# A change to a kernel

A Trainium2 kernel in raw Bass. Each change is traced through the code before it is run; then its result is given, and at the end why.

## The inputs

The reference program's inputs, by name, type and shape:

~~~text
L0_attn_src: float32 [4, 1024, 128]
L0_attn_ln1_g: float32 [128]
L0_attn_ln1_b: float32 [128]
L0_attn_ln2_g: float32 [128]
L0_attn_ln2_b: float32 [128]
L0_attn_W1: float32 [128, 512]
L0_attn_b1: float32 [512]
L0_attn_W2: float32 [512, 128]
L0_attn_b2: float32 [128]
L0_ffn_gate_w: float32 [8, 128]
L0_ffn_w1: float32 [8, 512, 128]
L0_ffn_b1: float32 [8, 512]
L0_ffn_w2: float32 [8, 128, 512]
L0_ffn_b2: float32 [8, 128]
L0_ffn_sw1: float32 [512, 128]
L0_ffn_sb1: float32 [512]
L0_ffn_sw2: float32 [128, 512]
L0_ffn_sb2: float32 [128]
L0_c: float32 [4, 128]
L0_wmod: float32 [128, 768]
~~~

## The kernel

This version passes the check below. Parts that the changes do not touch are left out, as marked.

~~~python
from contextlib import ExitStack
import concourse.bass as bass
from concourse import mybir
F32 = mybir.dt.float32
F16 = mybir.dt.float16
BF16 = mybir.dt.bfloat16
I32 = mybir.dt.int32
ALU = mybir.AluOpType
ACT = mybir.ActivationFunctionType
AX = mybir.AxisListType
P = 128
D = 128
F = 512
B = 4
S = 1024
NT = 32
NU = 8
NX = 9
EPS = 1e-5
BIG = -1e9
KB = S + 64
CAP = NT * P + P
ROW = D + 2
NTL = 2 * NT + 7
class Queue:
    def __init__(self, engine, sem):
        self.e, self.sem, self.n, self.seen = engine, sem, 0, {}
    def sig(self, ins):
        self.n += 1
        ins.then_inc(self.sem, 1)
        return (self.sem, self.n)
    def wait(self, *tokens):
        for t in tokens:
            if t is None:
                continue
            sem, v = t
            if self.seen.get(sem, 0) < v:
                self.e.wait_ge(sem, v)
                self.seen[sem] = v
class Stream:
    def __init__(self, sem):
        self.sem, self.n = sem, 0
    def start(self, q, out, in_):
        self.n += 16
        q.e.dma_start(out, in_).then_inc(self.sem, 16)
        return (self.sem, self.n)
def adaln_block_kernel(nc, src, c_t, wmod, ln1_g, ln1_b, ln2_g, ln2_b, aw1, ab1, aw2, ab2,
                       gate_t, w1_t, b1_t, w2_t, b2_r, out):
    ctx = ExitStack()
    with ctx:
        def sb(name, shape, dt=F32, stack=ctx):
            return stack.enter_context(nc.sbuf_tensor(name, shape, dt))
        def sem(name):
            return ctx.enter_context(nc.semaphore(name))
        pe = Queue(nc.tensor, sem("s_pe"))
        dv = Queue(nc.vector, sem("s_dv"))
        ac = Queue(nc.scalar, sem("s_ac"))
        po = Queue(nc.gpsimd, sem("s_po"))
        sp = Queue(nc.sync, sem("s_sp"))
        V, A, T, G = nc.vector, nc.scalar, nc.tensor, nc.gpsimd
        X = sb("X", [P, NT, D])
        H = sb("H", [P, NT, D])
        MOD = sb("MOD", [P, B, 7, D])
        SA, CA1, GA, SB, CB1, GB, BA = range(7)
# ... lines 65 to 79 left out
        NSTG = 2
# ... lines 81 to 83 left out
        idb = sb("idb", [P, P], BF16)
        i2 = sb("i2", [64, 32], F16)
        qm3 = sb("qm3", [96, 3, 4])
        qmask = sb("qmask", [96, 4])
# ... lines 88 to 91 left out
        NSC = 16
# ... lines 93 to 95 left out
        PAY = sb("PAY", [P, 2, 4, 2, ROW], I32)
        RT = sb("RT", [P, 2, 4, 5, 8])
        OO = sb("OO", [P, 2, 2, 4, 8])
        MB = sb("MB", [P, 2, 4, 8], BF16)
        gs = sb("gs", [P, 2, 4, 4])
        gs8 = sb("gs8", [P, 2, 8])
        SLF = sb("SLF", [P, 2, 2, 4])
        SL = sb("SL", [P, 2, 2, 4], I32)
        CAR = sb("CAR", [P, 8])
        CARB = sb("CARB", [P, 8], BF16)
        TOK = sb("TOK", [P, NT, 2], I32)
        codes = sb("codes", [P, 8])
        eoff = sb("eoff", [P, 8])
        lower = sb("lower", [P, P], BF16)
        onesb = sb("onesb", [P, P], BF16)
        xh = sb("xh", [P, 2, F], F16)
        xl = sb("xl", [P, 2, F], F16)
        r32 = sb("r32", [P, 2, F])
        hidden = [(sb("rh0", [P, 4, F], F16), sb("rl0", [P, 4, F], F16), r32)]
        ps = [ctx.enter_context(nc.psum_tensor(f"ps{i}", [P, 512], F32)) for i in range(8)]
        SM = ps[0:2]
        ST = ps[2:4]
        MISC = ps[4:8]
        tg = sb("tg", [P, 2, D])
        misc0 = ExitStack()
        ct = sb("ct", [P, 4], F32, misc0)
        sT = sb("sT", [P, 4], F32, misc0)
        sE = sb("sE", [P, 4], F32, misc0)
        sBc = sb("sBc", [P, 4, P], F32, misc0)
        wm = sb("wm", [P, 768], F32, misc0)
        b2row = sb("b2row", [1, NX + 1, D], F32, misc0)
        misc0.close()
        att = ExitStack()
        QB = sb("QB", [P, 4, 4, 8, 128], F16, att)
        KS = sb("KS", [P, 4, 2, KB], F16, att)
        QS = sb("QS", [96, 4, F], F16, att)
        PT = sb("PT", [P, 2, 2, F], F32, att)
        VP = sb("VP", [P, 2, 16, 32], F32, att)
        OS = sb("OS", [P, 2, 2, 2, 64], F32, att)
# ... lines 135 to 141 left out
        def bc(v):
            return v.unsqueeze(1).broadcast_to([P, 4, D])
        def unit(t, u):
            return t[:, 4 * u:4 * u + 4, :]
        d_x = [Stream(sem(f"d_x{u}")) for u in range(NU)]
        d_c = Stream(sem("d_c"))
        d_r = Stream(sem("d_r"))
        d_a = Stream(sem("d_a"))
        d_st = [Stream(sem(f"d_st{i}")) for i in range(NSTG)]
        d_k = [Stream(sem(f"d_k{u}")) for u in range(NU)]
        d_h = [Stream(sem(f"d_h{u}")) for u in range(NU)]
        d_m = [Stream(sem(f"d_m{u}")) for u in range(2 * NU)]
        scr = nc.dram_tensor("scr_heads", (NU, 2, P, F), F16, kind="Internal").ap()
        rows_d = nc.dram_tensor("scr_rows", (8 * CAP + P, ROW), I32, kind="Internal").ap()
        back_d = nc.dram_tensor("scr_back", (2 * NT * P, D), F32, kind="Internal").ap()
# ... lines 157 to 175 left out
        def select(tile, cond, fill, base, pattern, cm, *after):
            po.wait(*after)
            return po.sig(G.affine_select(out=tile, in_=tile, compare_op=cond, fill=fill, base=base,
                                          pattern=pattern, channel_multiplier=cm))
        def diag(t, base=0, before=None):
            z = before or po.sig(G.memset(t, 0.0))
            return select(t, ALU.not_equal, 1.0, base, [[-1, t.shape[-1]]], 1, z)
        k_c = {}
        k_c["id"] = diag(ident[:])
        def constants_a(_):
            z = po.sig(G.memset(qm3[:], 1.0))
            z = select(qm3[:], ALU.is_ge, 0.0, 0, [[-32, 3], [-8, 4]], 1, z)
            k_c["qm"] = select(qm3[:], ALU.is_ge, 0.0, 7, [[32, 3], [8, 4]], -1, z)
            z = po.sig(G.memset(d32[:], 0.0))
            k_c["d32"] = select(d32[:], ALU.not_equal, 1.0, 0, [[0, 4], [-1, 32]], 1, z)
            z = po.sig(G.memset(smm[:], 0.0))
            z = select(smm[:], ALU.is_ge, BIG, 0, [[0, 3], [1, 96]], -1, z)
            z = select(smm[:], ALU.is_ge, BIG, 64, [[0, 3], [-1, 96]], 1, z)
            z = select(smm[:, 1], ALU.is_ge, BIG, -32, [[1, 96]], 0, z)
            k_c["smm"] = select(smm[:, 2], ALU.is_ge, BIG, 63, [[-1, 96]], 0, z)
# ... lines 196 to 224 left out
        def rows_b2(_):
            po.wait(k_a)
            z = po.sig(G.tensor_copy(b2h[:], b2row[:]))
            po.wait(z)
            k_c["b2"] = po.sig(G.tensor_tensor(b2l[:], b2row[:], b2h[:], ALU.subtract))
# ... lines 230 to 245 left out
        ring_free = [None] * len(MISC)
        ring_idle = list(range(len(MISC)))
        def take():
            i = ring_idle.pop(0)
            pe.wait(ring_free[i])
            return i, MISC[i]
        def give(i, token):
            ring_free[i] = token
            ring_idle.append(i)
        k_mod = {}
        def silu(_):
            ac.wait(k_ct)
            k = ac.sig(A.activation(sE[:], ct[:], ACT.Exp, scale=-1.0))
            dv.wait(k)
            k = dv.sig(V.tensor_scalar(sE[:], sE[:], 1.0, None, ALU.add))
            dv.wait(k)
            k = dv.sig(V.reciprocal(sE[:], sE[:]))
            dv.wait(k)
            k = dv.sig(V.tensor_tensor(sT[:], ct[:], sE[:], ALU.mult))
            dv.wait(k)
            k_mod["s"] = dv.sig(V.tensor_copy(sBc[:], sT[:].unsqueeze(2).broadcast_to([P, 4, P])))
        def modulate(b):
            for hlf in range(2):
                i, bank = take()
                pe.wait(k_mod["s"], k_wm)
                k = pe.sig(T.matmul(bank[:, 0:384], sBc[:, b, :], wm[:, 384 * hlf:384 * hlf + 384],
                                    start=True, stop=True))
                dv.wait(k)
                z = dv.sig(V.tensor_copy(MOD[:, b, 3 * hlf:3 * hlf + 3, :],
                                         bank[:, 0:384].rearrange("p (a d) -> p a d", d=D)))
                give(i, z)
            dv.wait(z)
            for j in (CA1, CB1):
                k_mod[b] = dv.sig(V.tensor_scalar(MOD[:, b, j, :], MOD[:, b, j, :], 1.0, None, ALU.add))
        def gates(b):
            dv.wait(k_rows)
            for j in (GA, GB):
                g = MOD[:, b, j, :]
                z = dv.sig(V.tensor_scalar(tg[:, 0, :], g, 0.0, 2.0, ALU.is_ge, ALU.mult))
                z = dv.sig(V.scalar_tensor_tensor(tg[:, 1, :], g, -1.0, g, ALU.mult, ALU.max))
                dv.wait(z)
                z = dv.sig(V.tensor_scalar(tg[:, 1, :], tg[:, 1, :], 0.25, None, ALU.max))
                dv.wait(z)
                z = dv.sig(V.scalar_tensor_tensor(g, tg[:, 0, :], -1.0, tg[:, 1, :], ALU.add, ALU.mult))
                dv.wait(z)
            z = dv.sig(V.tensor_tensor(MOD[:, b, BA, :], MOD[:, b, GA, :], rows[:, 3, :], ALU.mult))
            k_mod["g", b] = dv.sig(V.tensor_tensor(MOD[:, b, GA, :], MOD[:, b, GA, :], rows[:, 2, :], ALU.mult))
        pieces = [(aw1, a1h[:], a1l[:]), (aw2.rearrange("(j p) d -> p j d", p=P), a2h[:], a2l[:])]
        for e in list(range(NX)):
            pieces.append((w1_t[:, e * F:(e + 1) * F], w1h[:, e, :], w1l[:, e, :]))
            pieces.append((w2_t[:, e * F:(e + 1) * F].rearrange("p (j d) -> p j d", d=D), w2c[:, e, :, 0, :], w2c[:, e, :, 1, :]))
        k_w = {}
        stg_free = {}
        k_st = {}
        def load_piece(n):
            w, hi, _ = pieces[n]
            i = n % NSTG
            sp.wait(stg_free.get(i))
            s = stg[:, i, :]
            if len(hi.shape) == 3:
                s = s.rearrange("p (j d) -> p j d", d=D)
            k_st[n] = d_st[i].start(sp, s, w)
        def split_piece(n):
            _, hi, lo = pieces[n]
            s = stg[:, n % NSTG, :]
            if len(hi.shape) == 3:
                s = s.rearrange("p (j d) -> p j d", d=D)
            ac.wait(k_st[n])
            k = ac.sig(A.activation(hi, s, ACT.Copy))
            po.wait(k, k_st[n])
            k_w[n] = stg_free[n % NSTG] = po.sig(G.tensor_tensor(lo, s, hi, ALU.subtract))
        def ln_stats(n, view, after):
            n %= NSC
# ... lines 319 to 341 left out
            return z
        def ln_apply(n, out, view, k_rstd, scale, shift, last=None):
            n %= NSC
            last = out if last is None else last
# ... lines 346 to 360 left out
        qb_free = {}
        k_hres = {}
        def transposed(view, hi, after, free):
            i, bank = take()
            pe.wait(k_c["id"], *after)
            for j in range(4):
                k = T.transpose(bank[:, 128 * j:128 * j + 128], view[:, j, :], ident[:])
            k = pe.sig(k)
            ac.wait(k, *free)
            return i, ac.sig(A.activation(hi, bank[:], ACT.Copy))
        def remainder(held, hi, lo, *free):
            i, kh = held
            dv.wait(kh, *free)
            k = dv.sig(V.tensor_tensor(lo, MISC[i][:], hi, ALU.subtract))
            give(i, k)
            return k
        ln1_r = {}
        ln1_h = {}
        def ln1_a(u):
            ln1_r[u] = ln_stats(u, unit(X, u), [k_x[u]])
        def ln1_b(u):
            b = u // 2
            dv.wait(k_mod[b])
            k_hres[u] = ln_apply(u, unit(H, u), unit(X, u), ln1_r[u], MOD[:, b, CA1, :], MOD[:, b, SA, :])
        def residual(u):
            b = u // 2
            po.wait(k_hres[u], k_mod["g", b])
            k_xb[u] = po.sig(G.tensor_tensor(unit(X, u), unit(X, u), bc(MOD[:, b, BA, :]), ALU.add))
        def ln1_c(u):
            ln1_h[u] = transposed(unit(H, u), hTh[:, u % 2, :], [k_hres[u]], [hT_sent.get(u - 2)])
        def ln1_d(u):
            b, i = u // 2, u % 2
            k = remainder(ln1_h[u], hTh[:, i, :], hTl[:, i, :], hT_sent.get(u - 2))
            sp.wait(k)
            d_h[u].start(sp, scr[u, 0], hTh[:, i, :])
            k = hT_sent[u] = d_h[u].start(sp, scr[u, 1], hTl[:, i, :])
            sp.wait(k, qs_free[0], ks_free.get(b - 2))
            off = 32 + F * (u % 2)
            part = [scr[u, hl].rearrange("(g r) n -> r g n", r=32) for hl in range(2)]
# ... lines 400 to 405 left out
        ks_free = {}
        def queries(n):
            u = n // 2
            dv.wait(k_K[u], k_c["qmask"], qb_free.get(n - 4), k_c["b2"])
            q = QS[:, :, 256 * (n % 2):256 * (n % 2) + 256].rearrange("p g (c q) -> p g c q", q=32)
            for h in range(4):
                z = dv.sig(V.tensor_scalar(QB[0:96, n % 4, :, :, 32 * h:32 * h + 32], q, qmask[:, h:h + 1], None,
                                           ALU.mult))
            k_qb[n] = z
            if n % 2:
                qs_free[0] = z
        sm_free = [None, None]
        k_mx = {}
        mx_free = {}
        def smax(n, c):
            i = c % 2
            u = n // 2
            cb = 8 * (n % 4) + c
            v = 1 if cb == 0 else 2 if cb == 31 else 0
            pe.wait(sm_free[i], k_qb[n], k_c["smm"], k_c["d32"], k_c["halo"])
            if cb == 15:
                pe.wait(k_K[u + 1])
            T.matmul(SM[i][:, 0:384].rearrange("p (g k) -> p g k", g=4), d32[:].rearrange("p h q -> p (h q)"),
                     smm[:, v].unsqueeze(1).broadcast_to([32, 4, 96]), start=True, stop=False, skip_group_check=True)
            for g in range(4):
                k = T.matmul(SM[i][:, 96 * g:96 * g + 96], QB[0:96, n % 4, g, c, :],
                             KS[0:96, g, (u // 2) % 2, 32 * cb:32 * cb + 96], start=False, stop=(g == 3),
                             skip_group_check=True)
            k_sm[n, c] = sm_free[i] = pe.sig(k)
        k_sm = {}
        def smax_reduce(n, c):
            i = c % 2
            dv.wait(k_sm[n, c], mx_free.get(n - 2))
            sm_free[i] = k_mx[n] = dv.sig(V.tensor_reduce(
                mx[:, n % 2, c, :], SM[i][:, 0:384].rearrange("p (g k) -> p g k", g=4), AX.X, ALU.max))
        k_m = {}
        nm_free = [None]
        nmT_free = [None]
        nm_k = {}
        nm_held = {}
        def maxima_a(n):
            dv.wait(k_mx[n], nm_free[0])
            mx_free[n] = nm_k[n] = dv.sig(V.tensor_scalar(nm[:], mx[:, n % 2].rearrange("p c g -> p g c"), -1.0,
                                                          None, ALU.mult))
        def maxima_b(n):
            i, bank = take()
            pe.wait(nm_k[n], k_c["id16"])
            nm_free[0] = pe.sig(T.transpose(bank[0:32, 0:64].bitcast(F16), nm[:].rearrange("p g c -> p (g c)"),
                                            id16[:]))
            nm_held[n] = i, nm_free[0]
        def maxima_c(n):
            i, k = nm_held[n]
            dv.wait(k, nmT_free[0])
            z = dv.sig(V.tensor_copy(nmT[:], MISC[i][0:32, 0:64].bitcast(F16)))
            give(i, z)
            sp.wait(z, qb_free.get(n - 4))
            k_m[n] = nmT_free[0] = d_m[n].start(sp, QB[96:97, n % 4].rearrange("p g c x -> p (g c) x"), nmT[:])
        st_free = [None, None]
        pt_free = {}
        vp_free = {}
        k_p = {}
        k_v = {}
        def scores(k):
            n, j = k // 4, k % 4
            b, jb = k // 16, k % 16
            v = 1 if jb == 0 else 2 if jb == 15 else 0
            for hf in range(2):
                pe.wait(st_free[hf], k_m[n], k_c["stm"], k_c["idb"], k_c["one"])
                T.matmul(ST[hf][:], idb[:], stm[:, v, :], start=True, stop=False, skip_group_check=True)
                for gg in range(2):
                    g = 2 * hf + gg
                    t = T.matmul(ST[hf][:, 256 * gg:256 * gg + 256], KS[0:97, g, b % 2, 64 * jb:64 * jb + 128],
                                 QB[0:97, n % 4, g, 2 * j:2 * j + 2, :].rearrange("p c x -> p (c x)"),
                                 start=False, stop=(gg == 1), skip_group_check=True)
                t = pe.sig(t)
                if hf == 1 and j == 3:
                    qb_free[n] = t
                ac.wait(t, pt_free.get(k - 2))
                st_free[hf] = k_p[k] = ac.sig(A.activation(PT[:, k % 2, hf, :], ST[hf][:], ACT.Exp))
            i, bank = take()
            pe.wait(k_c["i2"])
            for g in range(4):
                t = T.matmul(bank[:, 32 * g:32 * g + 32], KS[0:64, g, b % 2, 64 * jb:64 * jb + 128], i2[:],
                             start=True, stop=True)
            t = pe.sig(t)
            if jb == 15:
                ks_free[b] = t
            ac.wait(t, vp_free.get(k - 2), k_c["vp"])
            vo = VP[:, k % 2].rearrange("p (i hh) c -> p i hh c", hh=2)
            for hh in range(2):
                z = ac.sig(A.activation(
                    vo[:, :, hh, 16 * hh:16 * hh + 8],
                    bank[:, 0:128].rearrange("p (i hh d) -> p i hh d", hh=2, d=8)[:, :, hh, :], ACT.Copy))
            k_v[k] = z
            give(i, z)
        os_free = {}
        k_o = {}
        def weigh(k):
            i, OB = take()
            pe.wait(k_p[k], k_v[k])
            for r in range(2):
                for hh in range(2):
                    for j in range(4):
                        h = 8 * r + 2 * j + hh
                        g, hi = h // 4, h % 4
                        p = PT[:, k % 2, g // 2, 256 * (g % 2):256 * (g % 2) + 256].rearrange(
                            "p (c h q) -> p c h q", c=2, h=4)[:, :, hi, :]
                        t = T.matmul(OB[32 * j:32 * j + 32, 64 * r:64 * r + 64].rearrange("p (c q) -> p c q", c=2),
                                     VP[:, k % 2, h, :], p, start=(hh == 0), stop=(hh == 1),
                                     tile_position=(0, 32 * j), skip_group_check=True)
            t = pt_free[k] = vp_free[k] = pe.sig(t)
            ac.wait(t, os_free.get(k // 2 - 2))
            k_o[k] = ac.sig(A.activation(OS[:, (k // 2) % 2, :, k % 2, :],
                                         OB[:, 0:128].rearrange("p (r q) -> p r q", r=2), ACT.Copy))
            give(i, k_o[k])
        k_att = {}
        at_held = {}
        at_free = {}
        def attended_a(t):
            i, bank = take()
            pe.wait(k_o[2 * t], k_o[2 * t + 1], k_c["id"])
            for r in range(2):
                k = T.transpose(bank[:, 128 * r:128 * r + 128], OS[:, t % 2, r].rearrange("p a q -> p (a q)"), ident[:])
            os_free[t] = pe.sig(k)
            at_held[t] = i, os_free[t]
        def attended_b(t):
            i, k = at_held[t]
            o = MISC[i][:, 0:256].rearrange("p (h c) -> p h c", c=16)
            dv.wait(k, at_free.get(t - 2))
            z = dv.sig(V.reciprocal(rden[:, t % 2, :], o[:, :, 8]))
            dv.wait(z)
            at = rden[:, t % 2, :].unsqueeze(2).broadcast_to([P, 16, 8])
            z = dv.sig(V.tensor_tensor(atile[:, t % 2, :].rearrange("p (h d) -> p h d", d=8), o[:, :, 0:8], at,
                                       ALU.mult))
            give(i, z)
            po.wait(z)
            k_att[t] = at_free[t] = po.sig(G.tensor_tensor(H[:, t, :], H[:, t, :], atile[:, t % 2, :], ALU.add))
        r32_free = {}
        half_free = {}
        class Network:
            def __init__(self, hid, xhi, xlo, k_xT, w1, bias, func, w2, brow, k_wts):
                self.xhi, self.xlo, self.k_xT, self.w1, self.bias, self.func = xhi, xlo, k_xT, w1, bias, func
                self.w2, self.brow, self.k_wts = w2, brow, k_wts
                self.hid = hid
                self.rh, self.rl, self.r32 = hidden[hid]
                self.k_act, self.k_rest = {}, {}
            def layer1(self, j):
                i, bank = take()
                cs = slice(128 * j, 128 * j + 128)
                pe.wait(self.k_xT, *self.k_wts)
                T.matmul(bank[:], self.w1[0][:, cs], self.xhi, start=True, stop=False)
                T.matmul(bank[:], self.w1[0][:, cs], self.xlo, start=False, stop=False)
                k = self.k_read = pe.sig(T.matmul(bank[:], self.w1[1][:, cs], self.xhi, start=False, stop=True))
                ac.wait(k, r32_free.get((self.hid > 0, j % 2)), half_free.get(self.hid), k_a)
                ac.sig(A.activation(self.r32[:, j % 2, :], bank[:], self.func, bias=self.bias[:, j:j + 1]))
                self.k_act[j] = ac.sig(A.activation(self.rh[:, j, :], bank[:], self.func,
                                                    bias=self.bias[:, j:j + 1]))
                give(i, self.k_act[j])
            def rest(self, j):
                q = po if j % 2 else dv
                q.wait(self.k_act[j], half_free.get(self.hid))
                self.k_rest[j] = r32_free[self.hid > 0, j % 2] = q.sig(q.e.tensor_tensor(
                    self.rl[:, j, :], self.r32[:, j % 2, :], self.rh[:, j, :], ALU.subtract))
# ... lines 569 to 583 left out
        post = {}
        def ln2_a(u):
            post["r2", u] = ln_stats(8 + u, unit(H, u), [k_att[4 * u + i] for i in range(4)])
        def ln2_b(u):
            Hu = unit(H, u)
            post["x1", u] = ln_apply(8 + u, Hu, Hu, post["r2", u], rows[:, 0, :], rows[:, 1, :])
        xT_free = [None, None]
        def x1_T(u):
            post["x1T", u] = transposed(unit(H, u), xh[:, u % 2, :], [post["x1", u]], [xT_free[u % 2]])
        def x1_lo(u):
            k = remainder(post["x1T", u], xh[:, u % 2, :], xl[:, u % 2, :], xT_free[u % 2])
            post["ff", u] = Network(0, xh[:, u % 2, :], xl[:, u % 2, :], k, (a1h, a1l), ab1c, ACT.Relu, (a2h, a2l), NX,
                                    [k_w[0], k_w[1]])
        def ff_1(u, j):
            post["ff", u].layer1(j)
            xT_free[u % 2] = post["ff", u].k_read
        def ff_r(u, j):
            post["ff", u].rest(j)
        def ff_2(u):
            post["ff2", u] = post["ff", u].layer2()
        def ln3_a(u):
            Hu = unit(H, u)
            i, k = post["ff2", u]
            dv.wait(k)
            z = dv.sig(V.tensor_tensor(Hu, MISC[i][:].rearrange("p (t d) -> p t d", d=D), Hu, ALU.add))
            give(i, z)
            post["r3", u] = ln_stats(16 + u, Hu, [z])
        def ln3_b(u):
            dv.wait(k_xb[u])
            post["x2", u] = ln_apply(16 + u, unit(H, u), unit(H, u), post["r3", u], MOD[:, u // 2, GA, :], unit(X, u),
                                     unit(X, u))
        def ln4_a(u):
            post["r4", u] = ln_stats(24 + u, unit(X, u), [post["x2", u]])
        def ln4_b(u):
            post["h2", u] = ln_apply(24 + u, unit(H, u), unit(X, u), post["r4", u], MOD[:, u // 2, CB1, :],
                                     MOD[:, u // 2, SB, :])
        pay_free = {}
        def payload(u):
            hu = unit(H, u).unsqueeze(2).broadcast_to([P, 4, 2, D])
            ac.wait(post["h2", u], pay_free.get(u - 2))
            post["pay", u] = ac.sig(A.activation(PAY[:, u % 2].bitcast(F32)[:, :, :, 0:D], hu, ACT.Copy))
            po.wait(k_c["tok"], pay_free.get(u - 2))
            post["tok", u] = po.sig(G.tensor_copy(PAY[:, u % 2, :, :, D + 1], TOK[:, 4 * u:4 * u + 4, :]))
        def h2_T(u):
            post["h2T", u] = transposed(unit(H, u), xh[:, u % 2, :], [post["h2", u]], [xT_free[u % 2]])
        def h2_lo(u):
            post["h2l", u] = remainder(post["h2T", u], xh[:, u % 2, :], xl[:, u % 2, :], xT_free[u % 2])
        def gate_scores(u):
            i, bank = take()
            pe.wait(post["h2l", u], k_c["gt"])
            for t in range(4):
                o = bank[:, 8 * t:8 * t + 8]
                cs = slice(128 * t, 128 * t + 128)
                T.matmul(o, xh[:, u % 2, cs], gth[:], start=True, stop=False)
                T.matmul(o, xh[:, u % 2, cs], gtl[:], start=False, stop=False)
                k = T.matmul(o, xl[:, u % 2, cs], gth[:], start=False, stop=True)
            xT_free[u % 2] = pe.sig(k)
            post["lg", u] = i, xT_free[u % 2]
        def step(ins):
            z = dv.sig(ins)
            dv.wait(z)
            return z
        wide = [P, 4, 8]
        k_sl = {}
        def route_a(u):
            s = u % 2
            ex, lg = RT[:, s, :, 0, :], RT[:, s, :, 4, :]
            i, k = post["lg", u]
            dv.wait(k)
            z = step(V.tensor_copy(lg, MISC[i][:, 0:32].rearrange("p (t e) -> p t e", e=8)))
            give(i, z)
            step(V.tensor_reduce(gs[:, s, 0, :], lg, AX.X, ALU.max))
            z = dv.sig(V.tensor_tensor(ex, lg, gs[:, s, 0, :].unsqueeze(2).broadcast_to(wide), ALU.subtract))
            ac.wait(z)
            post["ex", u] = ac.sig(A.activation(ex, ex, ACT.Exp))
        def route_b(u):
            s = u % 2
            ex, eq, p2, pos, lg = (RT[:, s, :, n, :] for n in range(5))
            o1, o2 = OO[:, s, 0], OO[:, s, 1]
            def per_token(n):
                return gs[:, s, n, :].unsqueeze(2).broadcast_to(wide)
            dv.wait(post["ex", u], k_c["code"], pay_free.get(u - 2))
            step(V.tensor_reduce(gs[:, s, 1, :], ex, AX.X, ALU.add))
            step(V.reciprocal(gs[:, s, 2, :], gs[:, s, 1, :]))
            step(V.tensor_tensor(ex, ex, per_token(2), ALU.mult))
            cd = codes[:].unsqueeze(1).broadcast_to(wide)
            w = PAY[:, s].bitcast(F32)[:, :, :, D]
            def first_max(src, dst, weight):
                step(V.tensor_reduce(gs[:, s, 0, :], src, AX.X, ALU.max))
                dv.sig(V.tensor_copy(weight, gs[:, s, 0, :]))
                step(V.tensor_tensor(eq, src, per_token(0), ALU.is_equal))
                step(V.tensor_tensor(eq, eq, cd, ALU.mult))
                step(V.tensor_reduce(gs[:, s, 3, :], eq, AX.X, ALU.max))
                step(V.tensor_tensor(dst, eq, per_token(3), ALU.is_equal))
            first_max(ex, o1, w[:, :, 0])
            step(V.scalar_tensor_tensor(p2, o1, -2.0, ex, ALU.mult, ALU.add))
            first_max(p2, o2, w[:, :, 1])
            post["MB", u] = step(V.tensor_tensor(MB[:, s], o1, o2, ALU.add))
        def route_p(u):
            s = u % 2
            i, bank = take()
            pe.wait(post["MB", u], k_c["lower"], k_c["onesb"], k_c["car"])
            r = bank[:, 0:32].rearrange("p (t e) -> p t e", e=8)
            T.matmul(r, lower[:], MB[:, s], start=True, stop=False, skip_group_check=True)
            for t in range(3):
                T.matmul(r[:, t + 1:4, :], onesb[:], MB[:, s, t, :].unsqueeze(1).broadcast_to([P, 3 - t, 8]),
                         start=False, stop=False, skip_group_check=True)
            post["rank", u] = i, pe.sig(T.matmul(r, onesb[:], CARB[:].unsqueeze(1).broadcast_to(wide),
                                                 start=False, stop=True, skip_group_check=True))
        def route_c(u):
            s = u % 2
            pos = RT[:, s, :, 3, :]
            i, k = post["rank", u]
            dv.wait(k, k_c["code"])
            z = step(V.tensor_tensor(pos, MISC[i][:, 0:32].rearrange("p (t e) -> p t e", e=8),
                                     eoff[:].unsqueeze(1).broadcast_to(wide), ALU.add))
            give(i, z)
            step(V.tensor_tensor(OO[:, s], OO[:, s], pos.unsqueeze(1).broadcast_to([P, 2, 4, 8]), ALU.mult))
            step(V.tensor_reduce(SLF[:, s], OO[:, s], AX.X, ALU.add))
            k_sl[u] = dv.sig(V.tensor_copy(SL[:, s], SLF[:, s]))
            step(V.tensor_reduce(gs8[:, s], MB[:, s].rearrange("p t e -> p e t"), AX.X, ALU.add))
            step(V.tensor_tensor(CAR[:], CAR[:], gs8[:, s], ALU.add))
            k_c["car"] = dv.sig(V.tensor_copy(CARB[:], CAR[:]))
        d_s = [Stream(sem(f"d_s{u}")) for u in range(NU + 1)]
        def scatter(stream, index, row):
            stream.n += 16
            G.indirect_dma_start(rows_d, bass.IndirectOffsetOnAxis(ap=index, axis=0), row, None)\
             .then_inc(stream.sem, 16)
            return (stream.sem, stream.n)
        def dispatch(u, t):
            po.wait(k_sl[u], post["pay", u], post["tok", u])
            for c in range(2):
                k = scatter(d_s[u], SL[:, u % 2, c, t:t + 1], PAY[:, u % 2, t, c, :])
            if t == 3:
                pay_free[u] = k
        SHARED = NX - 1
        def shared_T(u):
            post["sT", u] = transposed(unit(H, u), xsh[:, u % 2, :], [post["h2", u]], [xs_free[u % 2]])
        def shared_lo(u):
            k = remainder(post["sT", u], xsh[:, u % 2, :], xsl[:, u % 2, :], xs_free[u % 2])
            post["sh", u] = Network(1 + u % 2, xsh[:, u % 2, :], xsl[:, u % 2, :], k, (w1h[:, SHARED], w1l[:, SHARED]),
                                    b1c[:, SHARED], ACT.Gelu, (w2c[:, SHARED, :, 0], w2c[:, SHARED, :, 1]), SHARED,
                                    [k_w[2 + 2 * SHARED], k_w[3 + 2 * SHARED]])
        def shared_1(u, j):
            post["sh", u].layer1(j)
            xs_free[u % 2] = post["sh", u].k_read
        def shared_r(u, j):
            post["sh", u].rest(j)
        def shared_2(u):
            post["s2", u] = post["sh", u].layer2()
        def shared_out(u):
            i, k = post["s2", u]
            dv.wait(k)
            z = step(V.tensor_tensor(gsh[:], MISC[i][:].rearrange("p (t d) -> p t d", d=D),
                                     bc(MOD[:, u // 2, GB, :]), ALU.mult))
            give(i, z)
            post["res", u] = step(V.tensor_tensor(unit(X, u), unit(X, u), gsh[:], ALU.add))
        stages = {}
        LATE = {6: {ln3_a: 69, ln3_b: 71, ln4_a: 72, ln4_b: 74, payload: 75, h2_T: 75, h2_lo: 76, gate_scores: 77,
                    route_a: 78, route_b: 79, route_p: 81, route_c: 82, dispatch: 83},
                7: {ln2_a: 68, ln2_b: 70, x1_T: 71, x1_lo: 72, ff_1: 73, ff_r: 74, ff_2: 77, ln3_a: 78, ln3_b: 80,
                    ln4_a: 81, ln4_b: 83, payload: 84, h2_T: 84, h2_lo: 85, gate_scores: 86, route_a: 87,
                    route_b: 88, route_p: 90, route_c: 91, dispatch: 92}}
        def every(period, count, *parts):
            start = {}
            for at, rank, f, *args in parts:
                start.setdefault(f, at)
                for u in range(count):
                    k = at + period * u
                    if period == 8 and f in LATE.get(u, ()):
                        k = LATE[u][f] + at - start[f]
                    stages.setdefault(k, []).append((rank, f, (u, *args)))
        every(8, NU, (-20, 1, ln1_a), (-17, 1, ln1_b), (-16, 2, ln1_c), (-15, 1, ln1_d), (9, 1, residual),
              (11, 1, ln2_a), (12, 1, ln2_b), (13, 2, x1_T), (14, 0, x1_lo),
              *[(15 + 2 * (j // 2), 2, ff_1, j) for j in range(4)],
              *[(16 + 2 * (j // 2), 1, ff_r, j) for j in range(4)],
              (19, 2, ff_2), (20, 0, ln3_a), (22, 1, ln3_b), (23, 1, ln4_a), (24, 1, ln4_b),
              (25, 3, payload), (25, 2, h2_T), (26, 0, h2_lo), (27, 2, gate_scores), (28, 0, route_a),
              (29, 1, route_b), (30, 2, route_p), (31, 0, route_c),
              *[(32 + t, 1, dispatch, t) for t in range(4)])
        every(4, 16, (-11, 0, queries), (-5, 1, maxima_a), (-4, 2, maxima_b), (-3, 0, maxima_c))
        every(2, NT, (3, 2, attended_a), (4, 0, attended_b))
        every(2, len(pieces), (-8, 1, load_piece), (-6, 1, split_piece))
        every(1, B - 1, (-14, 1, lambda n: modulate(n + 1)))
        every(16, B, (4, 1, gates))
        every(3, NU, (67, 2, shared_T), (68, 0, shared_lo),
              *[(69 + j // 2, 2, shared_1, j) for j in range(4)],
              *[(70 + j // 2, 1, shared_r, j) for j in range(4)],
              (72, 2, shared_2), (73, 0, shared_out))
        every(1, 1, (-20, 2, silu), (-18, 1, lambda _: modulate(0)), (-19, 1, constants_a), (-13, 1, constants_b),
              (-14, 1, clear), (-14, 1, rows_b2), (-8, 1, constants_c), (69, 1, lambda _: constants_d(_)),
              (92, 2, lambda _: counts(_)), (93, 0, lambda _: table(_)))
        def run(k):
            if 0 <= k < 64:
                scores(k)
            if 1 <= k <= 64:
                weigh(k - 1)
            for r, f, args in sorted(stages.get(k, []), key=lambda s: s[0]):
                if r < 1:
                    f(*args)
            if 0 <= k + 8 < 64:
                for c in range(2):
                    smax_reduce((k + 8) // 4, 2 * ((k + 8) % 4) + c)
            for r, f, args in sorted(stages.get(k, []), key=lambda s: s[0]):
                if r == 1:
                    f(*args)
            for r, f, args in sorted(stages.get(k, []), key=lambda s: s[0]):
                if r >= 2:
                    f(*args)
            if 0 <= k + 9 < 64:
                for c in range(2):
                    smax((k + 9) // 4, 2 * ((k + 9) % 4) + c)
        for k in range(-20, 67):
            run(k)
        att.close()
        att_done = [(q.sem, q.n) for q in (pe, dv, ac, po)]
        for q in (dv, ac, po, sp):
            q.wait(*att_done)
        r32s = sb("r32s", [P, 2, F])
        for i in (1, 2):
            hidden.append((sb(f"rh{i}", [P, 4, F], F16), sb(f"rl{i}", [P, 4, F], F16), r32s))
        xsh = sb("xsh", [P, 2, F], F16)
        xsl = sb("xsl", [P, 2, F], F16)
        xs_free = [None, None]
        gsh = sb("gsh", [P, 4, D])
        cnt = sb("cnt", [P, 8])
        t32 = sb("t32", [P, 8, 32])
        i32f = sb("i32f", [P, 32])
# ... lines 812 to 816 left out
        NW = (NTL + 7) // 8
        til = sb("til", [1, 8 * NW])
        ge = sb("ge", [1, 8 * NW, 8])
        gj = sb("gj", [1, 8 * NW, 8])
        sums = sb("sums", [1, 2, 8 * NW])
        EID = sb("EID", [1, NW], I32)
        eidf = sb("eidf", [1, NW, 8])
        oct8 = sb("oct8", [1, 8])
        word = sb("word", [1, NW])
        RWI = sb("RWI", [1, 8 * NW], I32)
        padi = sb("padi", [1, 8], I32)
        padf = sb("padf", [1, 8])
        base = sb("base", [1, 8])
        PADR = sb("PADR", [P, ROW], I32)
        NR, NY = 9, 5
        XT = sb("XT", [P, NR, ROW], I32)
        xT = sb("xT", [P, 4, 2, P], F16)
        g32 = sb("g32", [P, 3, F])
        gh = sb("gh", [P, 3, F], F16)
        gl = sb("gl", [P, 3, F], F16)
        ysb = sb("ysb", [P, NY, D])
        YB = sb("YB", [P, NT, D])
        b2s = sb("b2s", [2, NX + 1, D], F16)
        ones2 = sb("ones2", [2, P], F16)
        d_b = Stream(sem("d_b"))
        d_p = Stream(sem("d_p"))
        d_xt = [Stream(sem(f"d_xt{i}")) for i in range(NR)]
        d_y = [Stream(sem(f"d_y{i}")) for i in range(NY)]
        k_e = {}
        def constants_d(_):
            d_b.start(sp, b2s[0:1], b2h[:])
            k_e["b2s"] = d_b.start(sp, b2s[1:2], b2l[:])
            G.iota(i32f[:], pattern=[[P, 32]], base=0, channel_multiplier=0, allow_small_or_imprecise_dtypes=True)
            G.iota(til[:], pattern=[[1, 8 * NW]], base=0, channel_multiplier=0, allow_small_or_imprecise_dtypes=True)
            k_e["i"] = po.sig(G.iota(base[:], pattern=[[CAP, 8]], base=0, channel_multiplier=0,
                                     allow_small_or_imprecise_dtypes=True))
            for n in range(8):
                G.memset(oct8[:, n:n + 1], float(8 ** n))
            z = po.sig(G.memset(tri[:], 1.0))
            k_e["tri"] = select(tri[:], ALU.is_ge, 0.0, 0, [[1, 8], [-1, 8]], 0, z)
            k_e["o2"] = po.sig(G.memset(ones2[:], 1.0))
            z = po.sig(G.memset(PADR[:], 0))
# ... lines 859 to 862 left out
        def counts(_):
            i, bank = take()
            pe.wait(k_c["car"], k_c["onesb"])
            k_e["cnt"] = i, pe.sig(T.matmul(bank[:, 0:8], onesb[:], CARB[:], start=True, stop=True))
# ... lines 867 to 907 left out
        def expert(engine, i):
            if (engine, i // 8) not in words:
                words[engine, i // 8] = engine.value_load(EID[0:1, i // 8:i // 8 + 1], min_val=0, max_val=2 ** 24 - 1)
            return (words[engine, i // 8] >> 3 * (i % 8)) & 7
# ... lines 912 to 915 left out
        def fetch(i):
            sp.wait(*xt_free.get(i - NR, []))
            r = nc.sync.value_load(RWI[0:1, i:i + 1], min_val=0, max_val=8 * CAP)
            k_xt[i] = d_xt[i % NR].start(sp, XT[:, i % NR, :], rows_d[bass.ds(r, P), :])
        def turn(i):
            bank = TR[i % 2]
            pe.wait(k_xt[i], tr_free.get(i - 2))
            k = pe.sig(T.transpose(bank[:, 0:P], XT[:, i % NR, 0:D].bitcast(F32), ident[:]))
            ac.wait(k, xT_free.get(i - 4))
            k_hi[i] = ac.sig(A.activation(xT[:, i % 4, 0, :], bank[:, 0:P], ACT.Copy))
        def turn_rest(i):
            dv.wait(k_hi[i], xT_free.get(i - 4))
            k_xT[i] = tr_free[i] = dv.sig(V.tensor_tensor(xT[:, i % 4, 1, :], TR[i % 2][:, 0:P], xT[:, i % 4, 0, :],
                                                          ALU.subtract))
        def first(i):
            e = columns[i] = T.snap(expert(T, i) * F)
            bank = M1[i % 2]
            pe.wait(k_xT[i], m1_free.get(i - 2))
            for j in range(4):
                o = bank[:, 128 * j:128 * j + 128]
# ... lines 936 to 941 left out
            e = A.snap(expert(A, i) * 4)
            ac.wait(k, g_free.get(i - 3))
            for j in range(4):
                cs = slice(128 * j, 128 * j + 128)
                z = A.activation(g32[:, i % 3, cs], bank[:, cs], ACT.Gelu, bias=b1f[:, j:][:, bass.ds(e, 1)])
            k_act[i] = m1_free[i] = ac.sig(z)
        def first_rest(i):
            dv.wait(k_act[i], gh_free.get(i - 3))
            z = dv.sig(V.tensor_copy(gh[:, i % 3, :], g32[:, i % 3, :]))
            dv.wait(z)
            k_g[i] = g_free[i] = dv.sig(V.tensor_tensor(gl[:, i % 3, :], g32[:, i % 3, :], gh[:, i % 3, :],
                                                        ALU.subtract))
# ... lines 954 to 967 left out
        def scale(i):
            n, k = held[i]
            ac.wait(k, y_sent.get(i - NY))
            k_y[i] = ac.sig(A.activation(ysb[:, i % NY, :], MISC[n][:, 0:D], ACT.Copy,
                                         scale=XT[:, i % NR, :].bitcast(F32)[:, D:D + 1]))
# ... lines 973 to 1012 left out
_ORDER = ["src", "c_t", "wmod", "ln1_g", "ln1_b", "ln2_g", "ln2_b", "aw1", "ab1", "aw2", "ab2",
          "gate_t", "w1_t", "b1_t", "w2_t", "b2_r"]
def kernel(**inputs):
# ... lines 1016 to 1035 left out
    arrays, args = {}, []
    for name in _ORDER:
        a = np.ascontiguousarray(laid[name])
        arrays[f"in_{name}"] = a
        args.append(nc.dram_tensor(f"in_{name}", a.shape, mybir.dt.from_np(a.dtype), kind="ExternalInput").ap())
    o = nc.dram_tensor("out_0", (4, 1024, 128), mybir.dt.float32, kind="ExternalOutput").ap()
# ... lines 1042 to 1045 left out
~~~

## The check

Each version is built for the chip and then run in the instruction-level simulator with its race detector on. The run must end, and the outputs must be finite and agree with the reference within bounds. A version can fail by a data race, a semaphore race, a deadlock, NaN or inf, wrong values, a read of memory that it has not written, or a refusal by the build. The simulator fills memory that was never written with NaN and refuses most reads of bytes that still belong to an earlier tile. The race detector takes semaphore waits and drains, with what follows from them, as order. Queue order serves between TensorE's matmuls and transposes, except in the row-tile case below; on another engine it does not order a compute instruction's write after an earlier compute instruction's read, whatever the distance. It also counts as data races, when nothing orders them, two engines on one PSUM bank and 32-partition quadrant, reads included; two matmuls from different row tiles of one tiling mode into one bank and quadrant; and two Pool instructions in which different Q7 cores both read or both write the same 16 partitions, the cores being counted from each operand's start partition. A wait on an engine's compute instruction covers its earlier compute instructions. Most reads of SBUF or PSUM bytes last written under another tensor's name are refused, padding included.

## Change 1, to the kernel above

~~~diff
--- before.py
+++ after.py
@@ -115,9 +115,10 @@
         ps = [ctx.enter_context(nc.psum_tensor(f"ps{i}", [P, 512], F32)) for i in range(8)]
         SM = ps[0:2]
         ST = ps[2:4]
-        MISC = ps[4:8]
-        tg = sb("tg", [P, 2, D])
+        VO = ps[4]
+        MISC = ps[5:8]
         misc0 = ExitStack()
+        tg = sb("tg", [P, 2, 2, D], F32, misc0)
         ct = sb("ct", [P, 4], F32, misc0)
         sT = sb("sT", [P, 4], F32, misc0)
         sE = sb("sE", [P, 4], F32, misc0)
@@ -279,15 +280,14 @@
                 k_mod[b] = dv.sig(V.tensor_scalar(MOD[:, b, j, :], MOD[:, b, j, :], 1.0, None, ALU.add))
         def gates(b):
             dv.wait(k_rows)
-            for j in (GA, GB):
-                g = MOD[:, b, j, :]
-                z = dv.sig(V.tensor_scalar(tg[:, 0, :], g, 0.0, 2.0, ALU.is_ge, ALU.mult))
-                z = dv.sig(V.scalar_tensor_tensor(tg[:, 1, :], g, -1.0, g, ALU.mult, ALU.max))
-                dv.wait(z)
-                z = dv.sig(V.tensor_scalar(tg[:, 1, :], tg[:, 1, :], 0.25, None, ALU.max))
-                dv.wait(z)
-                z = dv.sig(V.scalar_tensor_tensor(g, tg[:, 0, :], -1.0, tg[:, 1, :], ALU.add, ALU.mult))
-                dv.wait(z)
+            g = MOD[:, b, GA:GB + 1:3, :]
+            z = dv.sig(V.tensor_scalar(tg[:, 0], g, 0.0, 2.0, ALU.is_ge, ALU.mult))
+            z = dv.sig(V.scalar_tensor_tensor(tg[:, 1], g, -1.0, g, ALU.mult, ALU.max))
+            dv.wait(z)
+            z = dv.sig(V.tensor_scalar(tg[:, 1], tg[:, 1], 0.25, None, ALU.max))
+            dv.wait(z)
+            z = dv.sig(V.scalar_tensor_tensor(g, tg[:, 0], -1.0, tg[:, 1], ALU.add, ALU.mult))
+            dv.wait(z)
             z = dv.sig(V.tensor_tensor(MOD[:, b, BA, :], MOD[:, b, GA, :], rows[:, 3, :], ALU.mult))
             k_mod["g", b] = dv.sig(V.tensor_tensor(MOD[:, b, GA, :], MOD[:, b, GA, :], rows[:, 2, :], ALU.mult))
         pieces = [(aw1, a1h[:], a1l[:]), (aw2.rearrange("(j p) d -> p j d", p=P), a2h[:], a2l[:])]
@@ -465,10 +465,23 @@
         vp_free = {}
         k_p = {}
         k_v = {}
+        vo_free = [None]
         def scores(k):
             n, j = k // 4, k % 4
             b, jb = k // 16, k % 16
             v = 1 if jb == 0 else 2 if jb == 15 else 0
+            pe.wait(k_c["i2"], vo_free[0])
+            for g in range(4):
+                t = T.matmul(VO[:, 32 * g:32 * g + 32], KS[0:64, g, b % 2, 64 * jb:64 * jb + 128], i2[:],
+                             start=True, stop=True)
+            t = pe.sig(t)
+            ac.wait(t, vp_free.get(k - 2), k_c["vp"])
+            vo = VP[:, k % 2].rearrange("p (i hh) c -> p i hh c", hh=2)
+            for hh in range(2):
+                z = ac.sig(A.activation(
+                    vo[:, :, hh, 16 * hh:16 * hh + 8],
+                    VO[:, 0:128].rearrange("p (i hh d) -> p i hh d", hh=2, d=8)[:, :, hh, :], ACT.Copy))
+            k_v[k] = vo_free[0] = z
             for hf in range(2):
                 pe.wait(st_free[hf], k_m[n], k_c["stm"], k_c["idb"], k_c["one"])
                 T.matmul(ST[hf][:], idb[:], stm[:, v, :], start=True, stop=False, skip_group_check=True)
@@ -478,31 +491,17 @@
                                  QB[0:97, n % 4, g, 2 * j:2 * j + 2, :].rearrange("p c x -> p (c x)"),
                                  start=False, stop=(gg == 1), skip_group_check=True)
                 t = pe.sig(t)
-                if hf == 1 and j == 3:
-                    qb_free[n] = t
+                if hf == 1:
+                    if j == 3:
+                        qb_free[n] = t
+                    if jb == 15:
+                        ks_free[b] = t
                 ac.wait(t, pt_free.get(k - 2))
                 st_free[hf] = k_p[k] = ac.sig(A.activation(PT[:, k % 2, hf, :], ST[hf][:], ACT.Exp))
-            i, bank = take()
-            pe.wait(k_c["i2"])
-            for g in range(4):
-                t = T.matmul(bank[:, 32 * g:32 * g + 32], KS[0:64, g, b % 2, 64 * jb:64 * jb + 128], i2[:],
-                             start=True, stop=True)
-            t = pe.sig(t)
-            if jb == 15:
-                ks_free[b] = t
-            ac.wait(t, vp_free.get(k - 2), k_c["vp"])
-            vo = VP[:, k % 2].rearrange("p (i hh) c -> p i hh c", hh=2)
-            for hh in range(2):
-                z = ac.sig(A.activation(
-                    vo[:, :, hh, 16 * hh:16 * hh + 8],
-                    bank[:, 0:128].rearrange("p (i hh d) -> p i hh d", hh=2, d=8)[:, :, hh, :], ACT.Copy))
-            k_v[k] = z
-            give(i, z)
         os_free = {}
         k_o = {}
         def weigh(k):
-            i, OB = take()
-            pe.wait(k_p[k], k_v[k])
+            pe.wait(k_p[k], k_v[k], vo_free[0])
             for r in range(2):
                 for hh in range(2):
                     for j in range(4):
@@ -510,14 +509,14 @@
                         g, hi = h // 4, h % 4
                         p = PT[:, k % 2, g // 2, 256 * (g % 2):256 * (g % 2) + 256].rearrange(
                             "p (c h q) -> p c h q", c=2, h=4)[:, :, hi, :]
-                        t = T.matmul(OB[32 * j:32 * j + 32, 64 * r:64 * r + 64].rearrange("p (c q) -> p c q", c=2),
+                        t = T.matmul(VO[32 * j:32 * j + 32, 64 * r:64 * r + 64].rearrange("p (c q) -> p c q", c=2),
                                      VP[:, k % 2, h, :], p, start=(hh == 0), stop=(hh == 1),
                                      tile_position=(0, 32 * j), skip_group_check=True)
             t = pt_free[k] = vp_free[k] = pe.sig(t)
             ac.wait(t, os_free.get(k // 2 - 2))
             k_o[k] = ac.sig(A.activation(OS[:, (k // 2) % 2, :, k % 2, :],
-                                         OB[:, 0:128].rearrange("p (r q) -> p r q", r=2), ACT.Copy))
-            give(i, k_o[k])
+                                         VO[:, 0:128].rearrange("p (r q) -> p r q", r=2), ACT.Copy))
+            vo_free[0] = k_o[k]
         k_att = {}
         at_held = {}
         at_free = {}
@@ -653,8 +652,10 @@
             z = step(V.tensor_copy(lg, MISC[i][:, 0:32].rearrange("p (t e) -> p t e", e=8)))
             give(i, z)
             step(V.tensor_reduce(gs[:, s, 0, :], lg, AX.X, ALU.max))
-            z = dv.sig(V.tensor_tensor(ex, lg, gs[:, s, 0, :].unsqueeze(2).broadcast_to(wide), ALU.subtract))
-            ac.wait(z)
+            post["lm", u] = dv.sig(V.tensor_tensor(ex, lg, gs[:, s, 0, :].unsqueeze(2).broadcast_to(wide), ALU.subtract))
+        def route_x(u):
+            ex = RT[:, u % 2, :, 0, :]
+            ac.wait(post["lm", u])
             post["ex", u] = ac.sig(A.activation(ex, ex, ACT.Exp))
         def route_b(u):
             s = u % 2
@@ -669,9 +670,8 @@
             cd = codes[:].unsqueeze(1).broadcast_to(wide)
             w = PAY[:, s].bitcast(F32)[:, :, :, D]
             def first_max(src, dst, weight):
-                step(V.tensor_reduce(gs[:, s, 0, :], src, AX.X, ALU.max))
-                dv.sig(V.tensor_copy(weight, gs[:, s, 0, :]))
-                step(V.tensor_tensor(eq, src, per_token(0), ALU.is_equal))
+                step(V.tensor_reduce(weight, src, AX.X, ALU.max))
+                step(V.tensor_tensor(eq, src, weight.unsqueeze(2).broadcast_to(wide), ALU.is_equal))
                 step(V.tensor_tensor(eq, eq, cd, ALU.mult))
                 step(V.tensor_reduce(gs[:, s, 3, :], eq, AX.X, ALU.max))
                 step(V.tensor_tensor(dst, eq, per_token(3), ALU.is_equal))
@@ -740,9 +740,9 @@
             post["res", u] = step(V.tensor_tensor(unit(X, u), unit(X, u), gsh[:], ALU.add))
         stages = {}
         LATE = {6: {ln3_a: 69, ln3_b: 71, ln4_a: 72, ln4_b: 74, payload: 75, h2_T: 75, h2_lo: 76, gate_scores: 77,
-                    route_a: 78, route_b: 79, route_p: 81, route_c: 82, dispatch: 83},
+                    route_a: 78, route_x: 78, route_b: 79, route_p: 81, route_c: 82, dispatch: 83},
                 7: {ln2_a: 68, ln2_b: 70, x1_T: 71, x1_lo: 72, ff_1: 73, ff_r: 74, ff_2: 77, ln3_a: 78, ln3_b: 80,
-                    ln4_a: 81, ln4_b: 83, payload: 84, h2_T: 84, h2_lo: 85, gate_scores: 86, route_a: 87,
+                    ln4_a: 81, ln4_b: 83, payload: 84, h2_T: 84, h2_lo: 85, gate_scores: 86, route_a: 87, route_x: 87,
                     route_b: 88, route_p: 90, route_c: 91, dispatch: 92}}
         def every(period, count, *parts):
             start = {}
@@ -753,19 +753,19 @@
                     if period == 8 and f in LATE.get(u, ()):
                         k = LATE[u][f] + at - start[f]
                     stages.setdefault(k, []).append((rank, f, (u, *args)))
-        every(8, NU, (-20, 1, ln1_a), (-17, 1, ln1_b), (-16, 2, ln1_c), (-15, 1, ln1_d), (9, 1, residual),
+        every(4, 16, (-11, 0, queries), (-5, 1, maxima_a), (-4, 2, maxima_b), (-3, 0, maxima_c))
+        every(8, NU, (-20, 1, ln1_a), (-17, 1, ln1_b), (-16, 2, ln1_c), (-15, 0, ln1_d), (9, 1, residual),
               (11, 1, ln2_a), (12, 1, ln2_b), (13, 2, x1_T), (14, 0, x1_lo),
               *[(15 + 2 * (j // 2), 2, ff_1, j) for j in range(4)],
               *[(16 + 2 * (j // 2), 1, ff_r, j) for j in range(4)],
               (19, 2, ff_2), (20, 0, ln3_a), (22, 1, ln3_b), (23, 1, ln4_a), (24, 1, ln4_b),
-              (25, 3, payload), (25, 2, h2_T), (26, 0, h2_lo), (27, 2, gate_scores), (28, 0, route_a),
-              (29, 1, route_b), (30, 2, route_p), (31, 0, route_c),
-              *[(32 + t, 1, dispatch, t) for t in range(4)])
-        every(4, 16, (-11, 0, queries), (-5, 1, maxima_a), (-4, 2, maxima_b), (-3, 0, maxima_c))
+              (25, 3, payload), (25, 2, h2_T), (26, 0, h2_lo), (27, 2, gate_scores), (28, 0, route_a), (29, 2, route_x),
+              (30, 1, route_b), (31, 2, route_p), (32, 0, route_c),
+              *[(33 + t, 1, dispatch, t) for t in range(4)])
         every(2, NT, (3, 2, attended_a), (4, 0, attended_b))
         every(2, len(pieces), (-8, 1, load_piece), (-6, 1, split_piece))
         every(1, B - 1, (-14, 1, lambda n: modulate(n + 1)))
-        every(16, B, (4, 1, gates))
+        every(1, B, (-15, 1, gates))
         every(3, NU, (67, 2, shared_T), (68, 0, shared_lo),
               *[(69 + j // 2, 2, shared_1, j) for j in range(4)],
               *[(70 + j // 2, 1, shared_r, j) for j in range(4)],
@@ -778,24 +778,20 @@
                 scores(k)
             if 1 <= k <= 64:
                 weigh(k - 1)
-            for r, f, args in sorted(stages.get(k, []), key=lambda s: s[0]):
-                if r < 1:
-                    f(*args)
-            if 0 <= k + 8 < 64:
-                for c in range(2):
-                    smax_reduce((k + 8) // 4, 2 * ((k + 8) % 4) + c)
-            for r, f, args in sorted(stages.get(k, []), key=lambda s: s[0]):
-                if r == 1:
-                    f(*args)
-            for r, f, args in sorted(stages.get(k, []), key=lambda s: s[0]):
-                if r >= 2:
-                    f(*args)
             if 0 <= k + 9 < 64:
                 for c in range(2):
                     smax((k + 9) // 4, 2 * ((k + 9) % 4) + c)
+            for _, f, args in sorted(stages.get(k, []), key=lambda s: s[0]):
+                f(*args)
+            if 0 <= k + 9 < 64:
+                for c in range(2):
+                    smax_reduce((k + 9) // 4, 2 * ((k + 9) % 4) + c)
         for k in range(-20, 67):
             run(k)
         att.close()
+        MISC.append(VO)
+        ring_free.append(vo_free[0])
+        ring_idle.append(len(MISC) - 1)
         att_done = [(q.sem, q.n) for q in (pe, dv, ac, po)]
         for q in (dv, ac, po, sp):
             q.wait(*att_done)
@@ -828,7 +824,7 @@
         padf = sb("padf", [1, 8])
         base = sb("base", [1, 8])
         PADR = sb("PADR", [P, ROW], I32)
-        NR, NY = 9, 5
+        NR, NY = 10, 5
         XT = sb("XT", [P, NR, ROW], I32)
         xT = sb("xT", [P, 4, 2, P], F16)
         g32 = sb("g32", [P, 3, F])
~~~

### Trace

1. The hunks in order.
   - `VO = ps[4]`, and MISC shrinks to `ps[5:8]`. `tg` becomes [P,2,2,D] and moves into `misc0`.
   - `gates` handles GA and GB together.
   - `scores` makes its V matmuls first, in VO. `ks_free` moves to the hf==1 matmul. `weigh` uses VO.
   - `route_x` is split out of `route_a`. `first_max` reduces straight into PAY.
   - LATE and the stage tables change: ln1_d rank 0, queries listed first, the route stages from route_b on one step later in the period-8 table, gates at -15..-12.
   - `run` puts smax before the stages and smax_reduce after them.
   - VO is appended to the ring after `att.close()`. NR goes from 9 to 10.

2. Does `tg` collide with what takes its bytes?
   - By declaration, misc0 is tg 2048 + 16*3 + sBc 2048 + wm 3072 + b2row 5120 = 12336 bytes. QB slots are 8192 bytes each, so tg lies under QB slot 0 and b2row reaches into slot 1.
   - Slot 0 is first written on DVE by queries(0) at k=-11. The last gates is b=3 at k=-12.
   - Its last tg read is `scalar_tensor_tensor(g, tg[:, 0], -1.0, tg[:, 1], ...)`, followed by `dv.wait(z)`. DVE therefore passes a wait on that read before writing QB.
   - Row 96 is written by DMA after `sp.wait(z, ...)` on a later DVE token, which covers it.
   - wm and sBc are read by PE; modulate(3) has `dv.wait(k)` after its last matmul, at k=-12. b2row is covered by `k_c["b2"]` in queries.
   - `clear` is left out. The bytes added here end near 12336, still below slot 2 at 16384.

3. Are the gates operands right and ready?
   - GA=2 and GB=5, so 2:6:3 selects 2 and 5. g is [P,2,128], as is tg[:,0].
   - modulate(b) runs at -18 for b=0 and at -14, -13, -12 for b=1..3. gates(b) runs at -15, -14, -13, -12.
   - In the shared stages both have rank 1, and the modulate `every` comes first, so the stable sort keeps modulate first. Its `dv.wait(z)` follows the second half's copy and covers both halves.
   - tg[:,0] and the first tg[:,1] are covered by one wait on the later token. The in-place max is waited too. The next b's write of tg[:,0] follows the wait of step 2.
   - BA and the final GA multiply are as before. Their consumers wait on `k_mod["g", b]` through residual.

4. Is VO ever shared by two engines?
   - Trip k=5: PE waits vo_free = k_o[3] (ACT's read in weigh(3)), then makes four V matmuls. ACT waits t, copies twice, and vo_free = k_v[5].
   - weigh(4): `pe.wait(k_p[k], k_v[k], vo_free[0])` waits k_v[5], then writes VO. ACT reads and vo_free = k_o[4].
   - Trip 0 has vo_free None and nobody used ps[4] before. Trip 64 has no scores and waits k_o[62].
   - V matmuls contract partitions 0:64 from row 0, weigh uses row tile 0. An ACT read waited by PE also stands between the two kinds, so no row-tile pair is open.
   - start=True in weigh clears each quadrant's bits before that group. The r=1 start comes after r=0 is complete, so no open sum is lost. The Trainium skill's PSUM page says that only bits are cleared, not data.

5. Do the moved V matmuls still have their inputs?
   - They now precede `pe.wait(k_m[n])`, but they read KS rows 0:64 only.
   - PE passed k_qb[n] in smax nine stages earlier, and DVE had waited k_K[u] before that. The overlap into the next unit at jb=7 is covered by `if cb == 15: pe.wait(k_K[u + 1])`, issued at k=16b-2.
   - halo is waited in smax as well. i2 is waited in place.
   - VP slots: `vp_free.get(k - 2)` is kept. `ks_free[b]` is the hf==1 signal at jb=15, later on PE than the V matmuls, so it covers them.

6. Can three MISC banks run out, making `ring_idle.pop(0)` fail?
   - Before k=67 held banks are taken at rank 2 and given back at rank 0 of the next stage. By k mod 8:
     - 0: ln1_c, maxima_b = 2.
     - 1: attended_a, h2_T, plus a momentary ff_1 = 3.
     - 3: attended_a, ff_2, gate_scores = 3.
     - 4: maxima_b = 1.
     - 5: attended_a, x1_T = 2.
     - 7: attended_a, route_p, momentary ff_1 = 3.
   - ln1_d at rank 0 gives its bank back in phase 1 before the takes.
   - scores and weigh no longer take. If they did, phase 3 would matter at the next stage's start.
   - From k=67 there are four banks. k=67 holds gate_scores(5), ff_2(6) and shared_T(0) = 3. k=71 holds route_p(5) and x1_T(7). k=75 holds h2_T(6) and shared_2(1), plus momentary ones.
   - The appended ring_free index is 3, matching len(MISC)-1. layer2 is left out, but its result is a single held bank.

7. smax order.
   - At k=-9 smax(0,0) and (0,1) use queries(0) from -11. They are reduced at the end of the stage, and sm_free becomes the DVE token that smax at k=-8 waits for.
   - The last pair for n is reduced at k=4n-6, and maxima_a(n) is at 4n-5. `mx_free.get(n-2)` was set at 4n-13.
   - Last trip: K=63 at k=54.
   - Every printed wait names an instruction already traced, so these in-order queues have no cycle.

8. ln1_d at rank 0 meets queries. At k=-7, queries(1) must set qs_free before ln1_d(1) overwrites QS. Both have rank 0, but the queries `every` now precedes the period-8 one, so queries(1) is first and `sp.wait(k, qs_free[0], ...)` sees its token. For b=2, ln1_d(4) at k=17 sees ks_free[0] from k=15; for b=3, k=33 sees k=31.

9. Route stages.
   - For unit u: route_a 28, route_x 29, route_b 30, route_p 31, route_c 32, dispatch 33..36, each +8u. post["lm"] precedes ac.wait and post["ex"] precedes route_b.
   - Late: unit 6 has route_a rank 0 and route_x rank 2 at 78, route_b 79. Unit 7 has 87, 87, 88.
   - pay_free(u-2) is set at 20+8u, before payload at 25+8u. For u=7, dispatch(5) ends at 76, before 84.
   - car: route_c(5) at 72 precedes route_p(6) at 81.

10. first_max writes fp32 maxima into PAY column D, under that name, through an SBUF view. `step` waits before the equality reads the same values back. The slot is free because route_b waits pay_free(u-2). Dispatch waits k_sl, later on DVE.

11. NR=10.
   - XT grows by 520 bytes and permanent tg gives back 1024, so the late total falls. One more semaphore is made.
   - fetch, turn and scale all index `i % NR`, and fetch waits `xt_free.get(i - NR, [])`.
   - The driving loop is left out, so its look-ahead stays unseen.

12. Nothing printed breaks. The riskiest new access is queries(0) writing QB over tg, closed by the `dv.wait(z)` after the last tg read in gates. Next is the three-bank ring, which peaks at exactly three. What remains is risk in unseen lines: the fetch look-ahead, or a bank taken in a left-out stage. The forecast is a pass.

Verdict before the run: it passes the check (chance of passing: 86 in 100).

### Result

The version passed the check.

## Why change 1 passed

A near version failed with a data race:

~~~text
RaceCondition: Single-core race (core 0)
WRITE(QS) without proper synchronization with prior op READ(QS) which is DVE instruction #75, but this WRITE is only synchronized with DVE instructions through #71. The current op is SDMA packets on HWDGE queue of SP (qSPDynamicHW) engines 0,1,2,3,4,5,6,7,8,9,10,11,12,13,14,15 (#23 on engine 0).
[cut]
~~~

From that version to this one (the hunks that bear on the fault; 9 others are left out):

~~~diff
--- before.py
+++ after.py
@@ -756,5 +754,6 @@
                         k = LATE[u][f] + at - start[f]
                     stages.setdefault(k, []).append((rank, f, (u, *args)))
-        every(8, NU, (-20, 1, ln1_a), (-17, 1, ln1_b), (-16, 2, ln1_c), (-15, 1, ln1_d), (9, 1, residual),
+        every(4, 16, (-11, 0, queries), (-5, 1, maxima_a), (-4, 2, maxima_b), (-3, 0, maxima_c))
+        every(8, NU, (-20, 1, ln1_a), (-17, 1, ln1_b), (-16, 2, ln1_c), (-15, 0, ln1_d), (9, 1, residual),
               (11, 1, ln2_a), (12, 1, ln2_b), (13, 2, x1_T), (14, 0, x1_lo),
               *[(15 + 2 * (j // 2), 2, ff_1, j) for j in range(4)],
@@ -764,9 +763,8 @@
               (30, 1, route_b), (31, 2, route_p), (32, 0, route_c),
               *[(33 + t, 1, dispatch, t) for t in range(4)])
-        every(4, 16, (-11, 0, queries), (-5, 1, maxima_a), (-4, 2, maxima_b), (-3, 0, maxima_c))
         every(2, NT, (3, 2, attended_a), (4, 0, attended_b))
         every(2, len(pieces), (-8, 1, load_piece), (-6, 1, split_piece))
         every(1, B - 1, (-14, 1, lambda n: modulate(n + 1)))
-        every(16, B, (4, 1, gates))
+        every(1, B, (-15, 1, gates))
         every(3, NU, (67, 2, shared_T), (68, 0, shared_lo),
               *[(69 + j // 2, 2, shared_1, j) for j in range(4)],
@@ -784,13 +782,6 @@
                 for c in range(2):
                     smax((k + 9) // 4, 2 * ((k + 9) % 4) + c)
-            for r, f, args in sorted(stages.get(k, []), key=lambda s: s[0]):
-                if r == 1:
-                    f(*args)
-            for r, f, args in sorted(stages.get(k, []), key=lambda s: s[0]):
-                if r < 1:
-                    f(*args)
-            for r, f, args in sorted(stages.get(k, []), key=lambda s: s[0]):
-                if r >= 2:
-                    f(*args)
+            for _, f, args in sorted(stages.get(k, []), key=lambda s: s[0]):
+                f(*args)
             if 0 <= k + 9 < 64:
                 for c in range(2):
~~~

The easiest place to break was QS. `ln1_d(1)` and `queries(1)` both run at k=-7. `queries(1)` reads QS with four DVE instructions, then sets `qs_free[0] = z`. `ln1_d(1)` starts the DMA that overwrites QS after `sp.wait(k, qs_free[0], ks_free.get(b - 2))`. That wait holds only the token stored when the line is traced.

In this version both stages have rank 0. The `queries` line now stands before the period-8 `every`, so the stable sort traces `queries(1)` first and the wait includes its reads.

The near version had `(-15, 1, ln1_d)` and ran its `r == 1` loop before `r < 1`. There `qs_free[0]` was still None, and the newest DVE token that the DMA waited behind was the remainder's, from the earlier `sp.wait(k)`. The message says WRITE(QS) was synchronized through DVE #71 while the READ(QS) was #75. The gap of four fits the four `tensor_scalar` reads of `queries(1)` traced right after the remainder; this pairing is likely, since the message names no source line.

The kernel before the change also gave `ln1_d` rank 1, but its `run` traced `r < 1` first. The deciding rule comes from the code and the message: a token must exist when the wait is traced. The Trainium skill's DMA page adds that any semaphore wait happens on the issuing sequencer, so nothing later holds the DMA back.

On a chip. No chip run of this version is shown, and a pass in the simulator leaves that open.

The trace in hindsight. The forecast was right. Step 8 decided it: it names `queries(1)` before `ln1_d(1)` at k=-7 and the `qs_free[0]` wait.

Step 6 is false twice: "attended_a, h2_T, plus a momentary ff_1 = 3" and "attended_a, route_p, momentary ff_1 = 3". The `ff_1` entries are listed first at rank 2 and each gives its bank back at once, so both phases peak at 2. Phase 3 does reach 3, so the ring still suffices. Tested against the code, the other steps' stage numbers hold.

The pass settles, for the check, the doubts left on the `fetch` loop of step 11, on `layer2` in step 6 and on `clear` in step 2; those rested on left-out lines.

To carry over. When a change reorders stages in a Python-traced schedule, check for each wait that reads a token from a shared slot such as `qs_free[0]` that the stage setting it is traced earlier, above all where both fall on the same k.
